# A change to a kernel

A Trainium2 kernel in raw Bass. Each change is traced through the code before it is run; then its result is given, and at the end why.

## The inputs

From the reference program:

~~~python
kernel_name = 'mk_adaln_d1_jaxref_r8_4c14a4'
~~~

The reference program's inputs, by name, type and shape:

~~~text
L0_attn_x: float32 [8, 256, 128]
L0_attn_w_down_q: float32 [64, 128]
L0_attn_w_down_kv: float32 [64, 128]
L0_attn_w_up_q: float32 [1024, 64]
L0_attn_w_up_k: float32 [1024, 64]
L0_attn_w_up_v: float32 [1024, 64]
L0_attn_w_out: float32 [128, 1024]
L0_attn_ln_scale: float32 [128]
L0_attn_ln_bias: float32 [128]
L0_ffn_gate_w: float32 [64, 128]
L0_ffn_gate_bias: float32 [64]
L0_ffn_eg_w: float32 [64, 64, 128]
L0_ffn_eu_w: float32 [64, 64, 128]
L0_ffn_ed_w: float32 [64, 128, 64]
L0_ffn_sg_w: float32 [128, 128]
L0_ffn_su_w: float32 [128, 128]
L0_ffn_sd_w: float32 [128, 128]
L0_c: float32 [8, 128]
L0_wmod: float32 [128, 768]
~~~

## The kernel

This version passes the check below. Parts that the changes do not touch are left out, as marked.

~~~python
from contextlib import ExitStack
import numpy as np
import concourse.bass as bass
from concourse import mybir
F32 = mybir.dt.float32
F32R = mybir.dt.float32r
ALU = mybir.AluOpType
ACT = mybir.ActivationFunctionType
AX = mybir.AxisListType
ds = bass.ds
P = 128
B, SEQ, D = 8, 256, 128
T = B * SEQ
NT = T // P
CH = 512
NCH = T // CH
H, DH, DL = 16, 64, 64
NP = H // 2
E, INTER, K_EXP = 64, 64, 6
G, K_GRP = 8, 4
NPAIR = 1 + E // 2
WCOL = 512
LN_EPS = 1e-5
QK_SCALE = DH ** -0.5
TAKEN = -3e38
FILLER = -2e38
SWAP = [i ^ 1 for i in range(32)]
def bcast(ap, axis, n):
    return ap.unsqueeze(axis).to_broadcast([*ap.shape[:axis], n, *ap.shape[axis:]])
def wait(eng, sem, value):
    if isinstance(value, int) and value <= 0:
        return
    eng.wait_ge(sem, value)
def chunks(eng):
    yield 0
    with eng.Fori(1, NCH) as c:
        yield c
def batches(eng):
    yield 0
    with eng.Fori(1, B - 1) as b:
        yield b
    yield B - 1
def steps(eng):
    for b in batches(eng):
        for j in range(NP):
            yield b * NP + j, b, j
def later(b, j, by):
    if j + by < 0:
        return None if isinstance(b, int) and b == 0 else (b - 1, j + by + NP)
    if j + by >= NP:
        return None if isinstance(b, int) and b == B - 1 else (b + 1, j + by - NP)
    return b, j + by
def pairs(eng):
    yield 0, 0
    yield 1, 1
    yield 2, 0
    with eng.Fori(1, (NPAIR - 1) // 2) as i:
        yield 2 * i + 1, 1
        yield 2 * i + 2, 0
def adaln_kernel(nc, io, out):
    ctx = ExitStack()
    with ctx:
        attn_mem, moe_mem = ExitStack(), ExitStack()
        def sb(name, shape, dt=F32, where=ctx):
            return where.enter_context(nc.sbuf_tensor(name, shape, dt))
        def sem(name):
            return ctx.enter_context(nc.semaphore(name))
        x_sb = sb("x_sb", [P, NT, D])
        mod = sb("mod", [P, B, 6, D])
# ... lines 70 to 83 left out
            def asb(name, shape, dt=F32):
                return sb(name, shape, dt, attn_mem)
            h0 = asb("h0", [P, NT, D])
            cq = asb("cq", [P, T], F32R)
            ckv = asb("ckv", [P, T], F32R)
# ... lines 89 to 92 left out
            w_up = asb("w_up", [P, 2, H * DH])
            w_up_hi = asb("w_up_hi", [P, 2, H * DH], F32R)
            w_up_lo = asb("w_up_lo", [P, 2, H * DH], F32R)
            wv_diag = asb("wv_diag", [P, NP, P])
            wo_t = asb("wo_t", [P, NP, D])
            w_vo = asb("w_vo", [P, NP, D])
            ln_col = asb("ln_col", [P, 2])
            c_t = asb("c_t", [P, B])
            c_rep = asb("c_rep", [P, B, P])
            w_mod = asb("w_mod", [P, 6 * D])
# ... lines 103 to 112 left out
            gate_sign = asb("gate_sign", [P, B, D])
            gate_size = asb("gate_size", [P, B, D])
            kv_now = asb("kv_now", [P, 2, DL])
            mix_t = [asb(f"mix_t{i}", [P, SEQ]) for i in range(2)]
            att_y = asb("att_y", [P, 2, D])
        with moe_mem:
            def msb(name, shape, dt=F32):
                return sb(name, shape, dt, moe_mem)
# ... lines 121 to 144 left out
        ps = ctx.enter_context(nc.psum_tensor("ps", [P, 8, CH], F32))
# ... lines 146 to 151 left out
        def ring(u, c, r):
            return ps[:, (3 * c + r) % 4, :]
        in_names = ("x", "c_t", "w_mod", "w_down", "w_up", "wv_diag", "wo_t", "ln_col", "rope",
                    "ident", "gate_w", "gate_b")
        in_x = [sem(f"in_x{c}") for c in range(NCH)]
        in_s = {n: sem("in_" + n) for n in in_names[1:]}
        in_w = [sem("in_w_even"), sem("in_w_odd")]
        (c_silu, c_spread, mod_mm, mod_copied, mod_one, w_up_split_hi, w_up_split,
         wvo_mm, wvo_ready) = map(sem, (
            "c_silu", "c_spread", "mod_mm", "mod_copied", "mod_one", "w_up_split_hi", "w_up_split",
            "wvo_mm", "wvo_ready"))
        st_a, ag_a, nm_a, ml_a, h0_ready, st_b, ag_b, hn_ready, hT_mm, hT_ready, \
            lat_mm, cq_hi, ckv_hi, ckvt_ready, cq_ready, ckv_ready = map(sem, (
                "st_a", "ag_a", "nm_a", "ml_a", "h0_ready", "st_b", "ag_b", "hn_ready",
                "hT_mm", "hT_ready", "lat_mm", "cq_hi", "ckv_hi", "ckvt_ready", "cq_ready", "ckv_ready"))
        up_mm, scaled_ready, swap_ready, sin_done, qk_ready, s_mm, max_ready, neg_ready, exp_done, \
            inv_ready, probs_ready, t_mm, t0_copied, t1_copied, kv_ready, pv_mm, mix_ready, fin_mm, \
            fin_copied, gated, x2_ready = map(sem, (
                "up_mm", "scaled_ready", "swap_ready", "sin_done", "qk_ready", "s_mm", "max_ready",
                "neg_ready", "exp_done", "inv_ready", "probs_ready", "t_mm", "t0_copied", "t1_copied",
                "kv_ready", "pv_mm", "mix_ready", "fin_mm", "fin_copied", "gated", "x2_ready"))
        rs_a, rs_b, rs_c = ([sem(f"var_{k}"), sem(f"rstd_{k}")] for k in "abc")
        half_ready, gate_step = sem("half_ready"), sem("gate_step")
        st_c, ag_c, nm_c, ml_c, h2_ready, h2t_mm, h2t_ready, h2hi_ready, h2lo_ready = map(sem, (
            "st_c", "ag_c", "nm_c", "ml_c", "h2_ready", "h2t_mm", "h2t_ready", "h2hi_ready",
            "h2lo_ready"))
        filler_ready, logit_mm, sig_ready, sc_ready, gm_ready, gtop, gtop_set, gpick, gmask_ready, \
            masked_ready, etop, etop_set, epick, comb_ready, csum_ready, ceps, cinv, comb2_ready, \
            combt_mm, comb_hi, combs_ready, ones_ready = map(sem, (
                "filler_ready", "logit_mm", "sig_ready", "sc_ready", "gm_ready", "gtop", "gtop_set",
                "gpick", "gmask_ready", "masked_ready", "etop", "etop_set", "epick", "comb_ready",
                "csum_ready", "ceps", "cinv", "comb2_ready", "combt_mm", "comb_hi", "combs_ready",
                "ones_ready"))
        whi_gu, wsplit_gu, whi_d, wsplit_d, gate_mm, upx_mm, sel_mm, silu_ready, hu_ready, he_ready, \
            hhi_ready, hlo_ready, down_mm = map(sem, (
                "whi_gu", "wsplit_gu", "whi_d", "wsplit_d", "gate_mm", "upx_mm", "sel_mm",
                "silu_ready", "hu_ready", "he_ready", "hhi_ready", "hlo_ready", "down_mm"))
# ... lines 189 to 192 left out
        def _(sp):
            sp.dma_start(c_t[:, :], io["c_t"]).then_inc(in_s["c_t"], 16)
            sp.dma_start(w_mod[:, :], io["w_mod"]).then_inc(in_s["w_mod"], 16)
            xv = io["x"].rearrange("(c t p) d -> c p t d", c=NCH, p=P)
            for c in range(NCH):
                sp.dma_start(x_sb[:, 4 * c:4 * c + 4, :], xv[c]).then_inc(in_x[c], 16)
            for name, tile in (("ident", ident), ("ln_col", ln_col), ("w_down", w_down), ("w_up", w_up),
                               ("rope", rope), ("wv_diag", wv_diag), ("wo_t", wo_t),
                               ("gate_w", gate_w)):
                t = tile[(slice(None),) * len(tile.shape)]
                sp.dma_start(t, io[name]).then_inc(in_s[name], 16)
            sp.dma_start(gate_b[:, :], io["gate_b"].to_broadcast([P, E])).then_inc(in_s["gate_b"], 16)
            for p, par in pairs(sp):
                wait(sp, wsplit_d, p - 1)
                sp.dma_start(w_raw[par][:, :], io["w_pairs"][ds(p, 1)].rearrange("o p n -> (o p) n")
                             ).then_inc(in_w[par], 16)
            ov = out.rearrange("(c t p) d -> c p t d", c=NCH, p=P)
            for c in range(NCH):
                sp.wait_ge(y_ready, c + 1)
                sp.dma_start(ov[c], y[c % 2][:, :, :]).then_inc(stored, 16)
                sp.wait_ge(stored, 16 * (c + 1))
        @block.tensor
        def _(pe):
            pe.wait_ge(c_spread, 1)
            pe.wait_ge(in_s["w_mod"], 16)
            for b in range(B):
                wait(pe, mod_copied, b - 1)
                k = 2 * (b % 2)
                pe.matmul(ps[:, k, :], c_rep[:, b, :], w_mod[:, 0:CH], start=True, stop=True)
                pe.matmul(ps[:, k + 1, 0:2 * D], c_rep[:, b, :], w_mod[:, CH:6 * D],
                          start=True, stop=True).then_inc(mod_mm, 1)
            pe.wait_ge(in_s["wv_diag"], 16)
            pe.wait_ge(in_s["wo_t"], 16)
            for j in range(NP):
                mm = pe.matmul(ps[:, 4 + j // 4, (j % 4) * D:(j % 4 + 1) * D], wv_diag[:, j, :],
                               wo_t[:, j, :], start=True, stop=True)
            mm.then_inc(wvo_mm, 1)
            pe.wait_ge(in_s["ident"], 16)
            pe.wait_ge(in_s["w_down"], 16)
            pe.wait_ge(mod_copied, B)
            pe.wait_ge(wvo_ready, 1)
            for c in chunks(pe):
                pe.wait_ge(hn_ready, 4 * c + 4)
                for k in range(4):
                    mm = pe.transpose(ps[:, 0, k * P:(k + 1) * P], hn[:, k, :], ident[:, :])
                mm.then_inc(hT_mm, 1)
                pe.wait_ge(hT_ready, c + 1)
                wait(pe, cq_ready, c)
                wait(pe, ckv_ready, c)
                wait(pe, ckvt_ready, c)
                pe.matmul(ps[:, 1, :], w_down[:, 0, :], hT[:, :], start=True, stop=True)
                pe.matmul(ps[:, 2, :], w_down[:, 1, :], hT[:, :], start=True, stop=True)
                for k in range(4):
                    mm = pe.matmul(ps[:, 3, k * DL:(k + 1) * DL], hT[:, k * P:(k + 1) * P],
                                   w_down[:, 1, 0:DL], start=True, stop=True)
                mm.then_inc(lat_mm, 1)
            pe.wait_ge(cq_ready, NCH)
            pe.wait_ge(ckv_ready, NCH)
            pe.wait_ge(ckvt_ready, NCH)
            pe.wait_ge(w_up_split, 1)
            def project(n, b, j):
                wait(pe, swap_ready, n - 1)
                for half, lat in ((0, cq), (1, ckv)):
                    for w in (w_up_hi, w_up_lo):
                        mm = pe.matmul(up_ps[j % 2][:, half * SEQ:(half + 1) * SEQ],
                                       w[:, half, j * P:(j + 1) * P], lat[:, ds(b * SEQ, SEQ)],
                                       start=(w is w_up_hi), stop=(w is w_up_lo))
                mm.then_inc(up_mm, 1)
            def score(n, b, j):
                pe.wait_ge(qk_ready, n + 1)
                wait(pe, exp_done, 4 * n)
                for qh in range(2):
                    for h in range(2):
                        r = slice(DH * h, DH * (h + 1))
                        mm = pe.matmul(s_ps[:, 2 * h + qh, :], qk[j % 4][r, qh * P:(qh + 1) * P],
                                       qk[j % 4][r, SEQ:2 * SEQ], start=True, stop=True)
                mm.then_inc(s_mm, 1)
            def turn(n, b, j):
                pe.wait_ge(probs_ready, n + 1)
                wait(pe, t0_copied, n)
                wait(pe, t1_copied, n)
                for h in range(2):
                    for kh in range(2):
                        for qh in range(2):
                            at = kh * SEQ + qh * P
                            mm = pe.transpose(t_ps[h][:, at:at + P],
                                              probs[j % 2][:, 2 * h + qh, kh * P:(kh + 1) * P], ident[:, :])
                    mm.then_inc(t_mm, 1)
            def mix(n, b, j):
                pe.wait_ge(t0_copied, n + 1)
                pe.wait_ge(t1_copied, n + 1)
                pe.wait_ge(kv_ready, b + 1)
                wait(pe, mix_ready, n)
                for kh in range(2):
                    for h in range(2):
                        mm = pe.matmul(o_ps[DL * h:DL * (h + 1), 0:SEQ], kv_now[:, kh, :],
                                       probs_t[j % 2][:, h, kh * SEQ:(kh + 1) * SEQ],
                                       start=(kh == 0), stop=(kh == 1))
                mm.then_inc(pv_mm, 1)
            def finish(n, b, j):
                pe.wait_ge(mix_ready, n + 1)
                if j == 0:
                    wait(pe, fin_copied, b)
                for qh in range(2):
                    mm = pe.matmul(f_ps[:, qh * D:(qh + 1) * D], mix_t[j % 2][:, qh * P:(qh + 1) * P],
                                   w_vo[:, j, :], start=(j == 0 and qh == 0), stop=(j == NP - 1),
                                   skip_group_check=True)
                mm.then_inc(fin_mm, 1)
            for n in range(3):
                project(n, 0, n)
# ... lines 303 to 312 left out
            for c in range(NCH):
                pe.wait_ge(h2_ready, c + 1)
                for k in range(4):
                    mm = pe.transpose(ps[:, c, k * P:(k + 1) * P], h2[:, 4 * c + k, :], ident[:, :])
                mm.then_inc(h2t_mm, 1)
            pe.wait_ge(in_s["gate_w"], 16)
            for c in range(NCH):
                pe.wait_ge(h2t_ready, c + 1)
                for k in range(4):
                    t = 4 * c + k
                    mm = pe.matmul(ps[:, 4 + t // 8, (t % 8) * E:(t % 8 + 1) * E],
                                   h2_t[:, t * P:(t + 1) * P], gate_w[:, :], start=True, stop=True)
            mm.then_inc(logit_mm, 1)
            def product(bank, w, par, cols, c, first=True, last=True):
                for a, x, k in ((w_hi, h2_hi, 0), (w_hi, h2_lo, 1), (w_lo, h2_hi, 2)):
                    mm = pe.matmul(bank, a[par][:, cols], x[:, c * CH:(c + 1) * CH],
                                   start=(k == 0), stop=(k == 2))
                return mm
            def down(u, c, par, first, last):
                pe.wait_ge(hlo_ready, u + 1)
                wcols = slice(384, 512)
                for a, x, k in ((w_hi, h_hi, 0), (w_hi, h_lo, 1), (w_lo, h_hi, 2)):
                    mm = pe.matmul(acc[c], a[par][:, wcols], x[c][:, :], start=(first and k == 0),
                                   stop=(last and k == 2), skip_group_check=True)
                mm.then_inc(down_mm, 1)
            pe.wait_ge(h2lo_ready, NCH)
            pe.wait_ge(sig_ready, 1)
            pe.wait_ge(ones_ready, 1)
            for p, par in pairs(pe):
                shared = isinstance(p, int) and p == 0
                pe.wait_ge(wsplit_gu, p + 1)
                for c in range(NCH):
                    u = p * NCH + c
                    wait(pe, he_ready, u - 1)
                    product(ring(u, c, 0), None, par, slice(0, 128), c).then_inc(gate_mm, 1)
                    wait(pe, silu_ready, u)
                    product(ring(u, c, 1), None, par, slice(128, 256), c).then_inc(upx_mm, 1)
                    wait(pe, hu_ready, u)
                    right = ones[:, :] if shared else comb_s[:, c * CH:(c + 1) * CH]
                    pe.matmul(ring(u, c, 2), w_hi[par][:, 256:384], right, start=True,
                              stop=True).then_inc(sel_mm, 1)
                    if shared and c < 2:
                        continue
                    if c == (2 if shared else 0):
                        pe.wait_ge(wsplit_d, p + 1 if shared else p)
                    down(u - 2, (c - 2) % 4, par if c >= 2 else 1 - par,
                         isinstance(p, int) and u - 2 < NCH, False)
                if shared:
                    pe.wait_ge(comb2_ready, 1)
                    pe.wait_ge(he_ready, NCH)
                    for k in range(NCH):
                        for i in range(4):
                            mm = pe.transpose(ps[:, k, i * P:(i + 1) * P], comb_2[:, 4 * k + i, :],
                                              ident[:, :])
                        mm.then_inc(combt_mm, 1)
                    pe.wait_ge(combs_ready, NCH)
            U = NPAIR * NCH
            down(U - 2, 2, 0, False, True)
            down(U - 1, 3, 0, False, True)
            for c in range(NCH):
                pe.wait_ge(yt_ready, c + 1)
                for k in range(4):
                    mm = pe.transpose(ps[:, c, k * P:(k + 1) * P], y_t[c % 2][:, k * P:(k + 1) * P],
                                      ident[:, :])
                mm.then_inc(y_mm, 1)
        @block.vector
        def _(dve):
            def wait_by_memset(sem, value):
                dve.wait_ge(sem, value)
                dve.memset(unused[:, :], 0.0)
            def layernorm_stats(src, t0, st, ag, rs, done):
                for k in range(4):
                    dve.bn_stats(stats[:, k, :], src(k)).then_inc(st, 1)
                wait_by_memset(st, 4 * done + 4)
                for k in range(4):
                    dve.bn_aggr(mv[:, k, :], stats[:, k, :]).then_inc(ag, 1)
                dve.wait_ge(ag, 4 * done + 4)
                dve.tensor_scalar(var_eps[:, :], mv[:, :, 1], LN_EPS, None, ALU.add).then_inc(rs[0], 1)
                dve.wait_ge(rs[1], done + 1)
            dve.wait_ge(c_silu, 1)
            dve.tensor_copy(c_rep[:, :, :], c_t[:, :].unsqueeze(2).to_broadcast([P, B, P])
                            ).then_inc(c_spread, 1)
            dve.wait_ge(w_up_split_hi, 1)
            dve.tensor_tensor(w_up_lo[:, :, :], w_up[:, :, :], w_up_hi[:, :, :], ALU.subtract
                              ).then_inc(w_up_split, 1)
            dve.wait_ge(wvo_mm, 1)
            dve.tensor_copy(w_vo[:, :, :], ps[:, 4:6, :].rearrange("p a (b d) -> p (a b) d", d=D)
                            ).then_inc(wvo_ready, 1)
            for c in range(NCH):
                dve.wait_ge(in_x[c], 16)
            dve.wait_ge(mod_one, 1)
            for c in chunks(dve):
                layernorm_stats(lambda k: x_sb[:, ds(c * 4 + k, 1), :], 0, st_a, ag_a, rs_a, c)
                for k in range(4):
                    dve.tensor_scalar(h0[:, ds(c * 4 + k, 1), :], x_sb[:, ds(c * 4 + k, 1), :],
                                      mv[:, k, 0:1], rstd[:, k:k + 1], ALU.subtract, ALU.mult
                                      ).then_inc(nm_a, 1)
                dve.wait_ge(nm_a, 4 * c + 4)
                h0c = h0[:, ds(c * 4, 4), :].rearrange("p (b t) d -> p b t d", t=2)
                dve.tensor_tensor(h0c, h0c, bcast(mod[:, ds(c * 2, 2), 1, :], 2, 2), ALU.mult
                                  ).then_inc(ml_a, 1)
                dve.wait_ge(ml_a, c + 1)
                dve.tensor_tensor(h0c, h0c, bcast(mod[:, ds(c * 2, 2), 0, :], 2, 2), ALU.add
                                  ).then_inc(h0_ready, 1)
                wait_by_memset(h0_ready, c + 1)
                layernorm_stats(lambda k: h0[:, ds(c * 4 + k, 1), :], 0, st_b, ag_b, rs_b, c)
                wait(dve, hT_mm, c)
                for k in range(4):
                    dve.tensor_scalar(hn[:, k:k + 1, :], h0[:, ds(c * 4 + k, 1), :],
                                      mv[:, k, 0:1], rstd[:, k:k + 1], ALU.subtract, ALU.mult
                                      ).then_inc(hn_ready, 1)
                for bank, lat, hi, ready in ((1, cq, cq_hi, cq_ready), (2, ckv, ckv_hi, ckv_ready)):
                    dve.wait_ge(hi, c + 1)
                    dve.tensor_tensor(lat[DL:P, ds(c * CH, CH)], ps[DL:P, bank, :],
                                      lat[DL:P, ds(c * CH, CH)], ALU.subtract).then_inc(ready, 1)
            dve.wait_ge(in_s["rope"], 16)
            def rotate(n, b, j):
                dve.wait_ge(up_mm, n + 1)
                wait(dve, qk_ready, n - 1)
                dve.tensor_tensor(scaled[j % 2][:, :].rearrange("p (a t) -> p a t", a=2),
                                  up_ps[j % 2].rearrange("p (a t) -> p a t", a=2),
                                  bcast(rope[:, 0, :], 1, 2), ALU.mult).then_inc(scaled_ready, 1)
                dve.stream_shuffle(swapped[j % 2][:, :], up_ps[j % 2], SWAP).then_inc(swap_ready, 1)
            def maximum(n, b, j):
                dve.wait_ge(s_mm, n + 1)
                dve.tensor_reduce(row_max[j % 2][:, :], s_ps, AX.X, ALU.max).then_inc(max_ready, 1)
                dve.wait_ge(max_ready, n + 1)
                dve.tensor_scalar(neg_max[j % 2][:, :], row_max[j % 2][:, :], -QK_SCALE, None, ALU.mult
                                  ).then_inc(neg_ready, 1)
            def invert(n, b, j):
                dve.wait_ge(exp_done, 4 * n + 4)
                dve.reciprocal(inv_sum[j % 2][:, :], row_sum[j % 2][:, :]).then_inc(inv_ready, 1)
            def copy_t0(n, b, j):
                dve.wait_ge(t_mm, 2 * n + 1)
                wait(dve, pv_mm, n - 1)
                dve.tensor_copy(probs_t[j % 2][:, 0, :], t_ps[0]).then_inc(t0_copied, 1)
            def output(b):
                dve.wait_ge(fin_mm, NP * b + NP)
                wait(dve, x2_ready, b)
                dve.tensor_tensor(att_y[:, :, :], f_ps.rearrange("p (t d) -> p t d", t=2),
                                  h0[:, ds(b * 2, 2), :], ALU.add).then_inc(fin_copied, 1)
            for n in range(3):
                rotate(n, 0, n)
            maximum(0, 0, 0)
            invert(0, 0, 0)
            for n, b, j in steps(dve):
                for stage, by in ((copy_t0, -1), (maximum, 1), (rotate, 3), (invert, 1)):
                    at = later(b, j, by)
                    if at:
                        stage(n + by, *at)
                if j == 1 and not (isinstance(b, int) and b == 0):
                    output(b - 1)
            copy_t0(B * NP - 1, B - 1, NP - 1)
            output(B - 1)
            dve.wait_ge(x2_ready, B)
            for c in range(NCH):
                layernorm_stats(lambda k: x_sb[:, 4 * c + k, :], 0, st_c, ag_c, rs_c, c)
                for k in range(4):
                    dve.tensor_scalar(h2[:, 4 * c + k, :], x_sb[:, 4 * c + k, :],
                                      mv[:, k, 0:1], rstd[:, k:k + 1], ALU.subtract, ALU.mult
                                      ).then_inc(nm_c, 1)
                dve.wait_ge(nm_c, 4 * c + 4)
                h2c = h2[:, 4 * c:4 * c + 4, :].rearrange("p (b t) d -> p b t d", t=2)
                dve.tensor_tensor(h2c, h2c, bcast(mod[:, 2 * c:2 * c + 2, 4, :], 2, 2), ALU.mult
                                  ).then_inc(ml_c, 1)
                dve.wait_ge(ml_c, c + 1)
# ... lines 479 to 487 left out
            sc = scores[:, :, 0:E]
            dve.tensor_tensor(sc, sc, bcast(gate_b[:, :], 1, NT), ALU.add).then_inc(sc_ready, 1)
            dve.wait_ge(sc_ready, 1)
            dve.tensor_reduce(grp[:, :, 0:G], sc.rearrange("p t (g e) -> p t g e", g=G), AX.X, ALU.max
                              ).then_inc(gm_ready, 1)
            dve.wait_ge(gm_ready, 1)
            for t in range(NT):
                dve.max(grp_top[:, t, :], grp[:, t, 0:G]).then_inc(gtop, 1)
            dve.wait_ge(gtop, NT)
            dve.memset(grp_top[:, :, K_GRP:8], FILLER).then_inc(gtop_set, 1)
# ... lines 498 to 510 left out
            for t in range(NT):
                dve.max(exp_top[:, t, :], scores[:, t, 0:E]).then_inc(etop, 1)
            dve.wait_ge(etop, NT)
            dve.memset(exp_top[:, :, K_EXP:8], FILLER).then_inc(etop_set, 1)
# ... lines 515 to 521 left out
            dve.wait_ge(comb_ready, 1)
            dve.tensor_reduce(comb_sum[:, :], comb[:, :, :], AX.X, ALU.add).then_inc(csum_ready, 1)
            dve.wait_ge(csum_ready, 1)
            dve.tensor_scalar(comb_sum[:, :], comb_sum[:, :], 1e-8, None, ALU.add).then_inc(ceps, 1)
            dve.wait_ge(ceps, 1)
            dve.reciprocal(comb_inv[:, :], comb_sum[:, :]).then_inc(cinv, 1)
            dve.wait_ge(cinv, 1)
            for half in range(2):
                ins = dve.tensor_tensor(comb_2[:, :, half * E:(half + 1) * E], comb[:, :, :],
                                        comb_inv[:, :].unsqueeze(2).to_broadcast([P, NT, E]), ALU.mult)
            ins.then_inc(comb2_ready, 1)
            for p, par in pairs(dve):
                for c in range(NCH):
# ... lines 535 to 544 left out
                if isinstance(p, int) and p == 0:
                    for k in range(NCH):
                        dve.wait_ge(comb_hi, k + 1)
                        cs = comb_s[E:P, k * CH:(k + 1) * CH]
                        dve.tensor_tensor(cs, ps[E:P, k, :], cs, ALU.subtract).then_inc(combs_ready, 1)
            for c in range(NCH):
                dve.wait_ge(y_mm, c + 1)
                wait(dve, stored, 16 * (c - 1))
                dve.tensor_tensor(y[c % 2][:, :, :].rearrange("p (b t) d -> p b t d", t=2),
                                  ps[:, c, :].rearrange("p (b t d) -> p b t d", t=2, d=D),
                                  bcast(mod[:, 2 * c:2 * c + 2, 5, :], 2, 2), ALU.mult
                                  ).then_inc(y_gated, 1)
                dve.wait_ge(y_gated, c + 1)
                dve.tensor_tensor(y[c % 2][:, :, :], y[c % 2][:, :, :], x_sb[:, 4 * c:4 * c + 4, :],
                                  ALU.add).then_inc(y_ready, 1)
        @block.scalar
        def _(act):
            act.wait_ge(in_s["c_t"], 16)
            act.activation(c_t[:, :], c_t[:, :], ACT.Silu).then_inc(c_silu, 1)
            act.wait_ge(in_s["w_up"], 16)
            act.copy(w_up_hi[:, :, :], w_up[:, :, :]).then_inc(w_up_split_hi, 1)
            for b in range(B):
                act.wait_ge(mod_mm, b + 1)
                k = 2 * (b % 2)
                act.copy(mod[:, b, :, :].rearrange("p a d -> p (a d)"),
                         ps[:, k:k + 2, :].rearrange("p a n -> p (a n)")[:, 0:6 * D]
                         ).then_inc(mod_copied, 1)
            act.wait_ge(in_s["ln_col"], 16)
            for c in chunks(act):
                act.wait_ge(hT_mm, c + 1)
                wait(act, lat_mm, c)
                act.activation(hT[:, :], ps[:, 0, :], ACT.Identity, bias=ln_col[:, 1:2],
                               scale=ln_col[:, 0:1]).then_inc(hT_ready, 1)
                act.wait_ge(lat_mm, c + 1)
                act.copy(cq[:, ds(c * CH, CH)], ps[:, 1, :]).then_inc(cq_hi, 1)
                act.copy(ckv[:, ds(c * CH, CH)], ps[:, 2, :]).then_inc(ckv_hi, 1)
                act.copy(ckv_tok[:, ds(c * 4, 4), :], ps[:, 3, 0:4 * DL].rearrange(
                    "p (t d) -> p t d", t=4)).then_inc(ckvt_ready, 1)
            def exponent(n, b, j):
                act.wait_ge(neg_ready, n + 1)
                wait(act, t_mm, 2 * (n - 1))
                wait(act, inv_ready, n - 1)
                for i in range(4):
                    act.activation(probs[j % 2][:, i, :], s_ps[:, i, :], ACT.Exp,
                                   bias=neg_max[j % 2][:, i:i + 1], scale=QK_SCALE,
                                   accum_out=row_sum[j % 2][:, i:i + 1]).then_inc(exp_done, 1)
            def copy_t1(n, b, j):
                act.wait_ge(t_mm, 2 * n + 2)
                wait(act, pv_mm, n - 1)
                act.copy(probs_t[j % 2][:, 1, :], t_ps[1]).then_inc(t1_copied, 1)
            def copy_mix(n, b, j):
                act.wait_ge(pv_mm, n + 1)
                wait(act, fin_mm, n - 1)
                act.copy(mix_t[j % 2][:, :], o_ps[:, 0:SEQ]).then_inc(mix_ready, 1)
            exponent(0, 0, 0)
            for n, b, j in steps(act):
# ... lines 601 to 606 left out
            for c in range(NCH):
                act.wait_ge(h2t_mm, c + 1)
                act.copy(h2_t[:, c * CH:(c + 1) * CH], ps[:, c, :]).then_inc(h2t_ready, 1)
            act.wait_ge(logit_mm, 1)
            act.activation(scores[:, :, 0:E], ps[:, 4:6, :].rearrange("p a (t e) -> p (a t) e", e=E),
                           ACT.Sigmoid).then_inc(sig_ready, 1)
            def silu(u, c):
                act.wait_ge(gate_mm, u + 1)
                wait(act, hu_ready, u - 3)
                act.activation(silu_g[c][:, :], ring(u, c, 0), ACT.Silu).then_inc(silu_ready, 1)
            def split_high(u, c):
                act.wait_ge(he_ready, u + 1)
                wait(act, down_mm, u - 3)
                act.copy(h_hi[c][:, :], h_e[c][:, :]).then_inc(hhi_ready, 1)
            for p, par in pairs(act):
                first = isinstance(p, int) and p == 0
# ... lines 623 to 626 left out
                if first:
                    for k in range(NCH):
                        act.wait_ge(combt_mm, k + 1)
                        act.copy(comb_s[:, k * CH:(k + 1) * CH], ps[:, k, :]).then_inc(comb_hi, 1)
            split_high(NPAIR * NCH - 1, 3)
            for c in range(NCH):
                act.wait_ge(down_mm, (NPAIR - 1) * NCH + c + 1)
                wait(act, y_mm, c - 1)
                act.copy(y_t[c % 2][:, :], acc[c]).then_inc(yt_ready, 1)
        @block.gpsimd
        def _(pool):
            pool.memset(minus_half[:, :], -0.5).then_inc(half_ready, 1)
            pool.memset(one[:, :], 1.0).then_inc(half_ready, 1)
            pool.wait_ge(half_ready, 2)
            def copy(to, of):
                return pool.tensor_tensor(to, of, one[:, 0:1].to_broadcast([P, of.shape[1]]), ALU.mult)
            def inverse_root(rs, done):
                pool.wait_ge(rs[0], done + 1)
                pool.tensor_tensor(rstd[:, :], var_eps[:, :], minus_half[:, :], ALU.pow).then_inc(rs[1], 1)
            pool.wait_ge(mod_copied, B)
            for a in (1, 4):
                ins = pool.tensor_scalar(mod[:, :, a, :], mod[:, :, a, :], 1.0, None, ALU.add)
            ins.then_inc(mod_one, 1)
            for c in chunks(pool):
                inverse_root(rs_a, c)
                inverse_root(rs_b, c)
            for i, a in enumerate((2, 5)):
                gate = mod[:, :, a, :]
                sign, size = gate_sign[:, :, :], gate_size[:, :, :]
                for k, step in enumerate((
                        lambda: pool.tensor_scalar(sign, gate, 0.0, 2.0, ALU.is_ge, ALU.mult),
                        lambda: pool.tensor_scalar(sign, sign, 1.0, None, ALU.subtract),
                        lambda: pool.tensor_tensor(size, gate, sign, ALU.mult),
                        lambda: pool.tensor_scalar(size, size, 0.25, None, ALU.max),
                        lambda: pool.tensor_tensor(gate, size, sign, ALU.mult))):
                    step().then_inc(gate_step, 1)
                    pool.wait_ge(gate_step, 5 * i + k + 1)
            pool.wait_ge(in_s["rope"], 16)
            def rotate(n, b, j):
                pool.wait_ge(swap_ready, n + 1)
                sw = swapped[j % 2][:, :].rearrange("p (a t) -> p a t", a=2)
                pool.tensor_tensor(sw, sw, bcast(rope[:, 1, :], 1, 2), ALU.mult).then_inc(sin_done, 1)
                pool.wait_ge(scaled_ready, n + 1)
                pool.wait_ge(sin_done, n + 1)
                wait(pool, s_mm, n - 3)
                pool.tensor_tensor(qk[j % 4][:, :], scaled[j % 2][:, :], swapped[j % 2][:, :], ALU.add
                                   ).then_inc(qk_ready, 1)
            def normalise(n, b, j):
                pool.wait_ge(inv_ready, n + 1)
                pool.tensor_tensor(probs[j % 2][:, :, :], probs[j % 2][:, :, :],
                                   inv_sum[j % 2][:, :].unsqueeze(2).to_broadcast([P, 4, SEQ]), ALU.mult
                                   ).then_inc(probs_ready, 1)
            def residual(b):
                pool.wait_ge(fin_copied, b + 1)
                pool.tensor_tensor(att_y[:, :, :], att_y[:, :, :],
                                   mod[:, ds(b, 1), 2, :].to_broadcast([P, 2, D]), ALU.mult
                                   ).then_inc(gated, 1)
                pool.wait_ge(gated, b + 1)
                pool.tensor_tensor(x_sb[:, ds(b * 2, 2), :], att_y[:, :, :], x_sb[:, ds(b * 2, 2), :],
                                   ALU.add).then_inc(x2_ready, 1)
            for n in range(3):
                rotate(n, 0, n)
            normalise(0, 0, 0)
            for n, b, j in steps(pool):
# ... lines 691 to 694 left out
                if j == 0:
                    wait(pool, pv_mm, n)
                    copy(kv_now[:, :, :].rearrange("p a d -> p (a d)"),
                         ckv_tok[:, ds(b * 2, 2), :].rearrange("p a d -> p (a d)")).then_inc(kv_ready, 1)
                if j == 2 and not (isinstance(b, int) and b == 0):
                    residual(b - 1)
            residual(B - 1)
            for c in range(NCH):
                inverse_root(rs_c, c)
            pool.wait_ge(fin_mm, B * NP)
            pool.memset(scores[:, :, E:E + 8], FILLER).then_inc(filler_ready, 1)
            pool.memset(grp[:, :, G:2 * G], FILLER).then_inc(filler_ready, 1)
# ... lines 707 to 709 left out
            def split_gu(p, par, value):
                pool.wait_ge(in_w[par], value)
                wait(pool, sel_mm, NCH * (p - 1))
                copy(w_hi[par][:, 0:384], w_raw[par][:, 0:384]).then_inc(whi_gu, 1)
                pool.wait_ge(whi_gu, p + 1)
                pool.tensor_tensor(w_lo[par][:, 0:256], w_raw[par][:, 0:256], w_hi[par][:, 0:256],
                                   ALU.subtract).then_inc(wsplit_gu, 1)
            def split_d(p, par):
                wait(pool, down_mm, NCH * (p - 1))
                copy(w_hi[par][:, 384:512], w_raw[par][:, 384:512]).then_inc(whi_d, 1)
                pool.wait_ge(whi_d, p + 1)
                pool.tensor_tensor(w_lo[par][:, 384:512], w_raw[par][:, 384:512], w_hi[par][:, 384:512],
                                   ALU.subtract).then_inc(wsplit_d, 1)
            split_gu(0, 0, 16)
            split_d(0, 0)
# ... lines 725 to 729 left out
            def split_low(u, c):
                pool.wait_ge(hhi_ready, u + 1)
                wait(pool, down_mm, u - 3)
                pool.tensor_tensor(h_lo[c][:, :], h_e[c][:, :], h_hi[c][:, :], ALU.subtract
                                   ).then_inc(hlo_ready, 1)
# ... lines 735 to 757 left out
def rope_tables():
    inv = 1.0 / 10000.0 ** (np.arange(0, DH, 2, dtype=np.float32) / DH)
    f = np.outer(np.arange(SEQ, dtype=np.float32), inv)
    cos = np.concatenate([np.cos(f), np.cos(f)], -1)[:, ::2]
    sin = np.concatenate([np.sin(f), np.sin(f)], -1)[:, ::2]
    feat = np.arange(P) % DH
    sign = np.where(feat % 2 == 0, -1.0, 1.0).astype(np.float32)
    return np.stack([cos[:, feat // 2].T, sin[:, feat // 2].T * sign[:, None]], 1).astype(np.float32)
def kernel(**inputs):
# ... lines 767 to 803 left out
    for name, v in f.items():
        v = np.ascontiguousarray(v)
        arrays["in_" + name] = v
        io[name] = nc.dram_tensor("in_" + name, v.shape, F32, kind="ExternalInput").ap()
    out = nc.dram_tensor("out_0", (T, D), F32, kind="ExternalOutput").ap()
# ... lines 809 to 812 left out
~~~

## The check

Each version is built for the chip and then run in the instruction-level simulator with its race detector on. The run must end, and the outputs must be finite and agree with the reference within bounds. A version can fail by a data race, a semaphore race, a deadlock, NaN or inf, wrong values, a read of memory that it has not written, or a refusal by the build. The simulator fills memory that was never written with NaN and refuses most reads of bytes that still belong to an earlier tile. The race detector takes semaphore waits and drains, with what follows from them, as order. Queue order serves between TensorE's matmuls and transposes, except in the row-tile case below; on another engine it does not order a compute instruction's write after an earlier compute instruction's read, whatever the distance. It also counts as data races, when nothing orders them, two engines on one PSUM bank and 32-partition quadrant, reads included; two matmuls from different row tiles of one tiling mode into one bank and quadrant; and two Pool instructions in which different Q7 cores both read or both write the same 16 partitions, the cores being counted from each operand's start partition. A wait on an engine's compute instruction covers its earlier compute instructions. Most reads of SBUF or PSUM bytes last written under another tensor's name are refused, padding included.

## Change 1, to the kernel above

~~~diff
--- before.py
+++ after.py
@@ -165,13 +165,14 @@
                 "st_a", "ag_a", "nm_a", "ml_a", "h0_ready", "st_b", "ag_b", "hn_ready",
                 "hT_mm", "hT_ready", "lat_mm", "cq_hi", "ckv_hi", "ckvt_ready", "cq_ready", "ckv_ready"))
         up_mm, scaled_ready, swap_ready, sin_done, qk_ready, s_mm, max_ready, neg_ready, exp_done, \
-            inv_ready, probs_ready, t_mm, t0_copied, t1_copied, kv_ready, pv_mm, mix_ready, fin_mm, \
+            inv_ready, probs0_ready, probs1_ready, t_mm, t0_copied, t1_copied, kv_ready, pv_mm, mix_ready, fin_mm, \
             fin_copied, gated, x2_ready = map(sem, (
                 "up_mm", "scaled_ready", "swap_ready", "sin_done", "qk_ready", "s_mm", "max_ready",
-                "neg_ready", "exp_done", "inv_ready", "probs_ready", "t_mm", "t0_copied", "t1_copied",
+                "neg_ready", "exp_done", "inv_ready", "probs0_ready", "probs1_ready", "t_mm", "t0_copied", "t1_copied",
                 "kv_ready", "pv_mm", "mix_ready", "fin_mm", "fin_copied", "gated", "x2_ready"))
         rs_a, rs_b, rs_c = ([sem(f"var_{k}"), sem(f"rstd_{k}")] for k in "abc")
-        half_ready, gate_step = sem("half_ready"), sem("gate_step")
+        half_ready, sign_ready, size_ready, gate_ready = map(sem, (
+            "half_ready", "sign_ready", "size_ready", "gate_ready"))
         st_c, ag_c, nm_c, ml_c, h2_ready, h2t_mm, h2t_ready, h2hi_ready, h2lo_ready = map(sem, (
             "st_c", "ag_c", "nm_c", "ml_c", "h2_ready", "h2t_mm", "h2t_ready", "h2hi_ready",
             "h2lo_ready"))
@@ -216,11 +217,14 @@
             pe.wait_ge(c_spread, 1)
             pe.wait_ge(in_s["w_mod"], 16)
             for b in range(B):
-                wait(pe, mod_copied, b - 1)
-                k = 2 * (b % 2)
-                pe.matmul(ps[:, k, :], c_rep[:, b, :], w_mod[:, 0:CH], start=True, stop=True)
-                pe.matmul(ps[:, k + 1, 0:2 * D], c_rep[:, b, :], w_mod[:, CH:6 * D],
-                          start=True, stop=True).then_inc(mod_mm, 1)
+                mm = pe.matmul(ps[:, b // 2, (b % 2) * 2 * D:(b % 2 + 1) * 2 * D], c_rep[:, b, :],
+                               w_mod[:, 0:2 * D], start=True, stop=True)
+                if b % 2:
+                    mm.then_inc(mod_mm, 1)
+            for b in range(B):
+                wait(pe, mod_copied, b - 3)
+                pe.matmul(ps[:, b % 4, :], c_rep[:, b, :], w_mod[:, 2 * D:6 * D], start=True,
+                          stop=True).then_inc(mod_mm, 1)
             pe.wait_ge(in_s["wv_diag"], 16)
             pe.wait_ge(in_s["wo_t"], 16)
             for j in range(NP):
@@ -229,7 +233,7 @@
             mm.then_inc(wvo_mm, 1)
             pe.wait_ge(in_s["ident"], 16)
             pe.wait_ge(in_s["w_down"], 16)
-            pe.wait_ge(mod_copied, B)
+            pe.wait_ge(mod_copied, B // 2 + B)
             pe.wait_ge(wvo_ready, 1)
             for c in chunks(pe):
                 pe.wait_ge(hn_ready, 4 * c + 4)
@@ -268,10 +272,9 @@
                                        qk[j % 4][r, SEQ:2 * SEQ], start=True, stop=True)
                 mm.then_inc(s_mm, 1)
             def turn(n, b, j):
-                pe.wait_ge(probs_ready, n + 1)
-                wait(pe, t0_copied, n)
-                wait(pe, t1_copied, n)
                 for h in range(2):
+                    pe.wait_ge((probs0_ready, probs1_ready)[h], 2 * n + 2 if h == 0 else n + 1)
+                    wait(pe, (t0_copied, t1_copied)[h], n)
                     for kh in range(2):
                         for qh in range(2):
                             at = kh * SEQ + qh * P
@@ -392,15 +395,16 @@
             dve.wait_ge(c_silu, 1)
             dve.tensor_copy(c_rep[:, :, :], c_t[:, :].unsqueeze(2).to_broadcast([P, B, P])
                             ).then_inc(c_spread, 1)
-            dve.wait_ge(w_up_split_hi, 1)
-            dve.tensor_tensor(w_up_lo[:, :, :], w_up[:, :, :], w_up_hi[:, :, :], ALU.subtract
-                              ).then_inc(w_up_split, 1)
-            dve.wait_ge(wvo_mm, 1)
-            dve.tensor_copy(w_vo[:, :, :], ps[:, 4:6, :].rearrange("p a (b d) -> p (a b) d", d=D)
-                            ).then_inc(wvo_ready, 1)
+            dve.wait_ge(mod_copied, B // 2)
+            dve.tensor_scalar(mod[:, :, 1, :], mod[:, :, 1, :], 1.0, None, ALU.add).then_inc(mod_one, 1)
             for c in range(NCH):
                 dve.wait_ge(in_x[c], 16)
             dve.wait_ge(mod_one, 1)
+            def latent_low(c):
+                for bank, lat, hi, ready in ((1, cq, cq_hi, cq_ready), (2, ckv, ckv_hi, ckv_ready)):
+                    dve.wait_ge(hi, c + 1)
+                    dve.tensor_tensor(lat[DL:P, ds(c * CH, CH)], ps[DL:P, bank, :],
+                                      lat[DL:P, ds(c * CH, CH)], ALU.subtract).then_inc(ready, 1)
             for c in chunks(dve):
                 layernorm_stats(lambda k: x_sb[:, ds(c * 4 + k, 1), :], 0, st_a, ag_a, rs_a, c)
                 for k in range(4):
@@ -421,10 +425,29 @@
                     dve.tensor_scalar(hn[:, k:k + 1, :], h0[:, ds(c * 4 + k, 1), :],
                                       mv[:, k, 0:1], rstd[:, k:k + 1], ALU.subtract, ALU.mult
                                       ).then_inc(hn_ready, 1)
-                for bank, lat, hi, ready in ((1, cq, cq_hi, cq_ready), (2, ckv, ckv_hi, ckv_ready)):
-                    dve.wait_ge(hi, c + 1)
-                    dve.tensor_tensor(lat[DL:P, ds(c * CH, CH)], ps[DL:P, bank, :],
-                                      lat[DL:P, ds(c * CH, CH)], ALU.subtract).then_inc(ready, 1)
+                if isinstance(c, int):
+                    dve.wait_ge(w_up_split_hi, 1)
+                    dve.tensor_tensor(w_up_lo[:, :, :], w_up[:, :, :], w_up_hi[:, :, :], ALU.subtract
+                                      ).then_inc(w_up_split, 1)
+                    dve.wait_ge(wvo_mm, 1)
+                    dve.tensor_copy(w_vo[:, :, :], ps[:, 4:6, :].rearrange("p a (b d) -> p (a b) d", d=D)
+                                    ).then_inc(wvo_ready, 1)
+                else:
+                    latent_low(c - 1)
+            latent_low(NCH - 1)
+            dve.wait_ge(mod_copied, B // 2 + B)
+            dve.tensor_scalar(mod[:, :, 4, :], mod[:, :, 4, :], 1.0, None, ALU.add).then_inc(mod_one, 1)
+            for i, a in enumerate((2, 5)):
+                gate = mod[:, :, a, :]
+                dve.tensor_scalar(gate_sign[:, :, :], gate, 0.0, 0.5, ALU.is_ge, ALU.subtract
+                                  ).then_inc(sign_ready, 1)
+                dve.wait_ge(sign_ready, i + 1)
+                dve.scalar_tensor_tensor(gate_size[:, :, :], gate, 4.0, gate_sign[:, :, :], ALU.mult,
+                                         ALU.mult).then_inc(size_ready, 1)
+                dve.wait_ge(size_ready, i + 1)
+                dve.scalar_tensor_tensor(gate, gate_size[:, :, :], 0.5, gate_sign[:, :, :], ALU.max,
+                                         ALU.mult).then_inc(gate_ready, 1)
+                dve.wait_ge(gate_ready, i + 1)
             dve.wait_ge(in_s["rope"], 16)
             def rotate(n, b, j):
                 dve.wait_ge(up_mm, n + 1)
@@ -442,13 +465,17 @@
             def invert(n, b, j):
                 dve.wait_ge(exp_done, 4 * n + 4)
                 dve.reciprocal(inv_sum[j % 2][:, :], row_sum[j % 2][:, :]).then_inc(inv_ready, 1)
+                dve.wait_ge(inv_ready, n + 1)
+                for i in range(2):
+                    dve.tensor_scalar(probs[j % 2][:, i, :], probs[j % 2][:, i, :],
+                                      inv_sum[j % 2][:, i:i + 1], None, ALU.mult).then_inc(probs0_ready, 1)
             def copy_t0(n, b, j):
                 dve.wait_ge(t_mm, 2 * n + 1)
                 wait(dve, pv_mm, n - 1)
                 dve.tensor_copy(probs_t[j % 2][:, 0, :], t_ps[0]).then_inc(t0_copied, 1)
             def output(b):
                 dve.wait_ge(fin_mm, NP * b + NP)
-                wait(dve, x2_ready, b)
+                dve.wait_ge(x2_ready, b + 1)
                 dve.tensor_tensor(att_y[:, :, :], f_ps.rearrange("p (t d) -> p t d", t=2),
                                   h0[:, ds(b * 2, 2), :], ALU.add).then_inc(fin_copied, 1)
             for n in range(3):
@@ -464,7 +491,8 @@
                     output(b - 1)
             copy_t0(B * NP - 1, B - 1, NP - 1)
             output(B - 1)
-            dve.wait_ge(x2_ready, B)
+            dve.wait_ge(x2_ready, B + 1)
+            dve.wait_ge(mod_one, 2)
             for c in range(NCH):
                 layernorm_stats(lambda k: x_sb[:, 4 * c + k, :], 0, st_c, ag_c, rs_c, c)
                 for k in range(4):
@@ -561,14 +589,16 @@
         def _(act):
             act.wait_ge(in_s["c_t"], 16)
             act.activation(c_t[:, :], c_t[:, :], ACT.Silu).then_inc(c_silu, 1)
+            for k in range(B // 2):
+                act.wait_ge(mod_mm, k + 1)
+                act.copy(mod[:, 2 * k:2 * k + 2, 0:2, :].rearrange("p b a d -> p b (a d)"),
+                         ps[:, k, :].rearrange("p (b d) -> p b d", b=2)).then_inc(mod_copied, 1)
+            for b in range(B):
+                act.wait_ge(mod_mm, B // 2 + b + 1)
+                act.copy(mod[:, b, 2:6, :].rearrange("p a d -> p (a d)"), ps[:, b % 4, :]
+                         ).then_inc(mod_copied, 1)
             act.wait_ge(in_s["w_up"], 16)
             act.copy(w_up_hi[:, :, :], w_up[:, :, :]).then_inc(w_up_split_hi, 1)
-            for b in range(B):
-                act.wait_ge(mod_mm, b + 1)
-                k = 2 * (b % 2)
-                act.copy(mod[:, b, :, :].rearrange("p a d -> p (a d)"),
-                         ps[:, k:k + 2, :].rearrange("p a n -> p (a n)")[:, 0:6 * D]
-                         ).then_inc(mod_copied, 1)
             act.wait_ge(in_s["ln_col"], 16)
             for c in chunks(act):
                 act.wait_ge(hT_mm, c + 1)
@@ -636,6 +666,7 @@
         @block.gpsimd
         def _(pool):
             pool.memset(minus_half[:, :], -0.5).then_inc(half_ready, 1)
+            pool.memset(att_y[:, :, :], 0.0).then_inc(x2_ready, 1)
             pool.memset(one[:, :], 1.0).then_inc(half_ready, 1)
             pool.wait_ge(half_ready, 2)
             def copy(to, of):
@@ -643,24 +674,9 @@
             def inverse_root(rs, done):
                 pool.wait_ge(rs[0], done + 1)
                 pool.tensor_tensor(rstd[:, :], var_eps[:, :], minus_half[:, :], ALU.pow).then_inc(rs[1], 1)
-            pool.wait_ge(mod_copied, B)
-            for a in (1, 4):
-                ins = pool.tensor_scalar(mod[:, :, a, :], mod[:, :, a, :], 1.0, None, ALU.add)
-            ins.then_inc(mod_one, 1)
             for c in chunks(pool):
                 inverse_root(rs_a, c)
                 inverse_root(rs_b, c)
-            for i, a in enumerate((2, 5)):
-                gate = mod[:, :, a, :]
-                sign, size = gate_sign[:, :, :], gate_size[:, :, :]
-                for k, step in enumerate((
-                        lambda: pool.tensor_scalar(sign, gate, 0.0, 2.0, ALU.is_ge, ALU.mult),
-                        lambda: pool.tensor_scalar(sign, sign, 1.0, None, ALU.subtract),
-                        lambda: pool.tensor_tensor(size, gate, sign, ALU.mult),
-                        lambda: pool.tensor_scalar(size, size, 0.25, None, ALU.max),
-                        lambda: pool.tensor_tensor(gate, size, sign, ALU.mult))):
-                    step().then_inc(gate_step, 1)
-                    pool.wait_ge(gate_step, 5 * i + k + 1)
             pool.wait_ge(in_s["rope"], 16)
             def rotate(n, b, j):
                 pool.wait_ge(swap_ready, n + 1)
@@ -673,10 +689,11 @@
                                    ).then_inc(qk_ready, 1)
             def normalise(n, b, j):
                 pool.wait_ge(inv_ready, n + 1)
-                pool.tensor_tensor(probs[j % 2][:, :, :], probs[j % 2][:, :, :],
-                                   inv_sum[j % 2][:, :].unsqueeze(2).to_broadcast([P, 4, SEQ]), ALU.mult
-                                   ).then_inc(probs_ready, 1)
+                pool.tensor_tensor(probs[j % 2][:, 2:4, :], probs[j % 2][:, 2:4, :],
+                                   inv_sum[j % 2][:, 2:4].unsqueeze(2).to_broadcast([P, 2, SEQ]), ALU.mult
+                                   ).then_inc(probs1_ready, 1)
             def residual(b):
+                pool.wait_ge(gate_ready, 1)
                 pool.wait_ge(fin_copied, b + 1)
                 pool.tensor_tensor(att_y[:, :, :], att_y[:, :, :],
                                    mod[:, ds(b, 1), 2, :].to_broadcast([P, 2, D]), ALU.mult
~~~

### Trace

1. The hunks, in order.
- Semaphores: `probs_ready` becomes `probs0_ready` and `probs1_ready`; `gate_step` becomes `sign_ready`, `size_ready`, `gate_ready`.
- PE mod: a first loop writes columns 0:256 of `w_mod` for two batches per bank into banks 0-3, four increments of `mod_mm`; a second loop writes columns 256:768 into bank `b % 4` behind `wait(pe, mod_copied, b - 3)`.
- PE: `mod_copied` wait goes from 8 to 12.
- PE `turn`: waits move inside the `h` loop.
- DVE start: the `w_up_lo` and `w_vo` work leaves; `mod[:, :, 1, :] + 1` arrives; `latent_low` is defined.
- DVE chunk loop: chunk 0 ends with the `w_up_lo` and `w_vo` work, later chunks with `latent_low(c - 1)`; then `mod[..4..] + 1` and the gate clamp.
- DVE `invert` scales `probs[..][:, 0:2]`; `output` waits `x2_ready >= b + 1`.
- DVE: `x2_ready >= B + 1`, `mod_one >= 2`.
- ACT: 4 + 8 copies out of banks 0-3, ahead of the `w_up_hi` copy.
- Pool: memset of `att_y` increments `x2_ready`; the +1 and clamp blocks are removed; `normalise` covers 2:4; `residual` waits `gate_ready`.

2. Does the chunk loop now hold a cycle? PE waits `pe.wait_ge(wvo_ready, 1)` before its chunk loop. DVE raises `wvo_ready` at the end of chunk 0, after `hn_ready` reaches 4. Its chunk 0 needs `mod_copied >= 4`, Pool's `rs` increments, `wait(dve, hT_mm, 0)` (skipped), `w_up_split_hi` and `wvo_mm`. PE issues `wvo_mm` before the wait on `wvo_ready`. ACT raises `w_up_split_hi` after its 12 copies, which need `mod_mm` up to 12, and PE's largest wait there is `mod_copied >= 4` at b=7. So chunk 0 completes. At chunk c, PE waits `cq_ready >= c`. DVE raises it in `latent_low(c - 1)`, which needs `cq_hi >= c`, the result of PE chunk c-1. For c=1: `cq_hi >= 1` comes from PE chunk 0, which needs `hn_ready >= 4`. For c=3: `latent_low(2)`, then `latent_low(3)` brings `cq_ready` to 4 = NCH. No cycle forms.

3. `mod_mm` and `mod_copied` counts. First PE loop: b=0 writes bank 0 columns 0:256, b=1 bank 0 columns 256:512 and increments `mod_mm` to 1. b=3 gives 2 (bank 1), b=5 gives 3 (bank 2), b=7 gives 4 (bank 3). Both matmuls in a bank use `start=True, stop=True`. The Trainium skill, page "PSUM — Partial Sum Buffer", states that a first matmul clears written-bits and not data, so the first half survives. ACT copy k waits `mod_mm >= k + 1` and reads the whole bank k, then raises `mod_copied` to k+1. The second ACT loop waits `mod_mm >= 5 + b` and raises `mod_copied` to 5 + b. The totals are 12 and 12, matching `B // 2 + B`. Columns 256:768 give 512 fp32 values, one bank, matching `mod[:, b, 2:6, :]`.

4. Is bank `b % 4` free when the second PE loop writes it? The wait is `wait(pe, mod_copied, b - 3)`, and `wait` returns without an instruction for a value <= 0.
- b=0: value -3, no wait. The matmul writes all of bank 0. Its reader is ACT copy k=0, which signals `mod_copied` = 1. PE has executed no wait on `mod_copied` so far.
- b=1, 2, 3: values -2, -1, 0, no wait. They write banks 1, 2, 3, read by ACT copies k=1, 2, 3.
- b=4: value 1. It writes bank 0, whose last reader is the second-loop copy b=0, signalled at `mod_copied` = 5.
- b=7: value 4. It writes bank 3, whose reader (second-loop copy b=3) signals 8.
In every trip the safe value is b+1 and the code waits for b-3, four short. The four first-loop increments are not counted. The only earlier PE waits are `c_spread` and `in_s["w_mod"]`, which carry no order on ACT's copies. `c_spread` follows from `c_silu`, an ACT instruction that precedes the copies. ACT copy 0 is ordered after matmul b=1 only. So the second-loop matmul b=0 writes bank 0 with nothing ordering it against ACT's read of bank 0: a write after read across engines. The Trainium skill, page "PSUM — Partial Sum Buffer", also gives TensorE and ScalarE on one bank and quadrant at once as a collision. This is a data race, and no semaphore edge exists on any schedule.

5. DVE's `mod[:, :, 1, :] + 1` waits `mod_copied >= 4`. That value comes only from ACT in its own order, so it covers the four copies that write sections 0 and 1. ACT's later copies write sections 2:6, which are disjoint bytes. `dve.wait_ge(mod_one, 1)` orders the read in chunk 0. Section 4 waits 12, and `mod_one >= 2` guards its reader.

6. Banks 4-5: the `w_vo` matmuls write them while ACT reads only banks 0-3. DVE's copy waits `wvo_mm`, and PE's chunk loop starts after `wvo_ready` and `mod_copied >= 12`. Banks 1 and 2 in `latent_low`: the read follows `cq_hi`/`ckv_hi`, and PE's overwrite waits `cq_ready`/`ckv_ready >= c`. `ckv_hi` covers ACT's read of bank 2; ACT then reads bank 3, a different bank.

7. Gate clamp values: sign = ±0.5, size = 4·g·sign = 2|g|, result = max(2|g|, 0.5)·(±0.5) = ±max(|g|, 0.25), the same as the removed Pool block. Order: each step waits on the previous one, and `gate_ready >= i + 1` precedes the rewrite of `gate_sign` at i=1 and covers the earlier read of `gate_size`. Both SBUF inputs start at partition 0. Pool's `residual` waits `gate_ready >= 1` for section 2.

8. `probs` split. `s_ps` index is `2 * h + qh`, so h=0 reads slices 0, 1 and h=1 reads 2, 3. DVE raises `probs0_ready` twice per step: n=0 needs 2, n=63 needs 128, as `2 * n + 2` gives. Pool raises `probs1_ready` once per step. `inv_ready >= n + 1` on DVE orders the reciprocal before its use as a scalar. ACT's rewrite at step n+2 waits `t_mm >= 2n + 2`, which follows both scalings. The reciprocal rewriting `inv_sum[j % 2]` at n+2 follows `exp_done`, hence that same chain. The `t_ps` definitions and PE's stage loop are left out (lines 146-151, 303-312), so the bank separation of `t_ps[0]` and `t_ps[1]` is not traced.

9. `x2_ready`: the memset gives 1, each `residual` adds one, total 9 = B + 1. `output(0)` waits 1 (memset done); `output(7)` waits 8 (`residual(6)` done). `residual(0)` needs `fin_copied >= 1`, so value 1 can only be the memset. Pool's `half_ready >= 2` wait covers the memset too.

10. Weighing: steps 2, 5-7 and 9 close on printed waits, and step 8 closes as far as the lines are printed. The fault in step 4 sits among the first matmuls of the kernel and lacks an ordering edge on every schedule. The waits there are too small, never unsatisfiable, so no hang comes first. Overwritten `mod` values would be a later consequence. The forecast is a data race on PSUM bank 0 between the second-loop matmul b=0 and ACT copy k=0.

Verdict before the run: it fails with a data race (chance of passing: 2 in 100).

### Result

The version failed with a data race.

~~~text
PsumBankConflict: PSUM bank conflict (core 0): Activation READ(ps) and the earlier PE WRITE(ps) both use PSUM bank 0, partitions 0-31, and nothing orders them: the earlier instruction is PE instruction #9 and engine Activation is only synchronized with PE instructions through #2.
Prior Instruction I-120 :  PE Matmult out=[dt.float32@ps_set:[[4096, 128], [1, 512]]] in=[dt.float32@w_mod_set+256:[[768, 128], [1, 512]], dt.float32@c_rep_set:[[1024, 128], [1, 128]]] start_tensor_calc=True stop_tensor_calc=True tile_size=(128, 128) tile_position=(0, 0)  update:S[mod_mm]++1
Current Instruction I-2599 : ACT TensorCopy wait:S[mod_mm]>=1 out=[dt.float32@mod_set:[[6144, 128], [768, 2], [1, 256]]] in=[dt.float32@ps_set:[[4096, 128], [1, 512]]]  update:S[mod_copied]++1
~~~

## Trying a fix

Step 4 found this: PE instruction #9 is the second-loop matmul `b=0` (`w_mod_set+256`), while ACT's copy `k=0` is synchronized through PE #2 only, at `mod_mm>=1`. `b - 3` omits the four first-loop copies; every trip needs `b + 1`.

~~~diff
--- before.py
+++ after.py
@@ -223,5 +223,5 @@
                     mm.then_inc(mod_mm, 1)
             for b in range(B):
-                wait(pe, mod_copied, b - 3)
+                wait(pe, mod_copied, b + 1)
                 pe.matmul(ps[:, b % 4, :], c_rep[:, b, :], w_mod[:, 2 * D:6 * D], start=True,
                           stop=True).then_inc(mod_mm, 1)
~~~

Value `b + 1` is ACT copy `k=b` for banks 0-3 and second-loop copy `b - 4` afterwards, so each overwrite follows the last read of its bank. The largest wait, 8 at `b=7`, needs `mod_mm` at 8, which `b=3` supplies, so no deadlock arises. In the delayed `latent_low` loop, the `st` wait also orders the rewrite of `mv` after the `hn` reads. What remains is a fault in left-out lines, such as the PE stage loop. Chance of passing: 90 in 100.

The patched version passed the check.

The patched version passed the simulator's check and was not run on a chip. The patch cures the fault: `b + 1` is the count that the last reader of bank `b % 4` signals, so it adds no order beyond need. It keeps the whole change and gives up only the unguarded overlap of the second-loop matmuls with ACT's copies of the same bank.

## Why change 1 failed

Two engines on one PSUM bank and quadrant need an order between their accesses, which here only a semaphore wait could give; the check and the Trainium skill, page "PSUM — Partial Sum Buffer", give the rule. Before the change, `wait(pe, mod_copied, b - 1)` sufficed, since trip b reused the banks of trip b-2. On a chip, that page gives a collision error and wrong reads on overlap; a late copy would put batch 0's sections 2 and 3 into its sections 0 and 1.

The trace in hindsight. Step 4 decided it and holds: it compared the coded b-3 with the safe b+1 over the trips and named the pair and the bank before the run. The shortfall at b=4 to 7 is in the same line, and the patched version closes it too. Step 8 rested on left-out lines for `t_ps` and PE's stage loop and said so. The patched version differs only in the one wait, so its pass settles that doubt for the simulator's check; nothing follows for the chip.

To carry over. When a change adds increments ahead of a loop on a semaphore that guards the reuse of a buffer, such as a PSUM bank, recount for each trip the value that the buffer's last reader signals. Check too the trips where a helper such as `wait` drops the instruction for a value <= 0.
